# A change to a kernel

A Trainium2 kernel in Tile for eight cores. Each change is traced through the code before it is run; then its result is given, and at the end why.

## The inputs

From the reference program:

~~~python
kernel_name = 'mk_xattn_ffn_d1_seqx_r4_1e1269'
~~~

The reference program's inputs, by name, type and shape, before any split over the cores:

~~~text
x: bfloat16 [4, 512, 512]
ctx_512: bfloat16 [4, 512, 128]
L0_xattn_W0: bfloat16 [8, 128, 64]
L0_xattn_a_self0: bfloat16 [8, 64]
L0_xattn_a_neigh0: bfloat16 [8, 64]
L0_xattn_b0: bfloat16 [8, 64]
L0_xattn_W1: bfloat16 [8, 512, 64]
L0_xattn_a_self1: bfloat16 [8, 64]
L0_xattn_a_neigh1: bfloat16 [8, 64]
L0_xattn_b1: bfloat16 [8, 64]
L0_ffn_gate_up_proj: bfloat16 [4, 512, 1024]
L0_ffn_down_proj: bfloat16 [4, 512, 512]
~~~

## The kernel

This version passes the check below. Lines that stand in the diff are not repeated here, as marked.

~~~python
from concourse import bass, mybir
from concourse.libnrt import (
    TRN2_NUM_CORES_PER_NODE,
    PhysicalAddress,
    get_dma_mask_from_physical,
    logical_to_physical_core_id,
)
from concourse.masks import make_identity
BF = mybir.dt.bfloat16
F32 = mybir.dt.float32
ALU = mybir.AluOpType
ACTF = mybir.ActivationFunctionType
ENG = mybir.EngineType
H = 8
O = 64
MASKV = -10000000000.0
def input_shard_spec():
    pair = ("core_a", "core_b")
    return {"x": (pair, "hbm", None), "ctx_512": (pair, None, None)}
def _route(arm, dst_rank):
    logical = arm.logical
    target = logical - logical % 8 + dst_rank
    phys = logical_to_physical_core_id(target, arm.node_id_4, trn_type="TRN2")
    mask = get_dma_mask_from_physical(arm.pa.phys, phys)
    return PhysicalAddress.from_phys(phys), mask
def kernel(tc, ins, outs):
    nc = tc.nc
    PE, ACT, DVE, POOL, SP = nc.tensor, nc.scalar, nc.vector, nc.gpsimd, nc.sync
    ins = {k: v[tuple(slice(None) for _ in v.shape)] for k, v in ins.items()}
    x, ctx, out = ins["x"], ins["ctx_512"], outs[0]
    out = out[tuple(slice(None) for _ in out.shape)]
    with (
        tc.sbuf_pool(name="const", bufs=1) as cp,
        tc.sbuf_pool(name="work", bufs=2) as wp,
        tc.psum_pool(name="big", bufs=2) as pb,
        tc.psum_pool(name="tp", bufs=2) as pt,
        tc.psum_pool(name="acc", bufs=2) as pa,
    ):
        hT = cp.tile([128, 2, 4, 128], BF, name="hT")
# ... lines 40 to 64 stand in the diff
            for k in range(2):
                SP.dma_start(xm[0:64, :, k, :], xv[0][:, :, bass.ds((own, oth)[k], 256)])
                ACT.dma_start(xm[64:128, :, k, :], xv[1][:, :, bass.ds((owna, otha)[k], 256)])
            brow = cp.tile([128, 2, 512], BF, name="brow")
            DVE.memset(brow[:], 0.0)
            for l in range(2):
                SP.dma_start(
                    brow[0:1, l, :], ins["L0_xattn_b%d" % l].rearrange("h o -> (h o)").unsqueeze(0)
                )
            W1 = cp.tile([128, 4, H, O], BF, name="W1")
            for kc in range(4):
                SP.dma_start(
                    W1[:, kc],
# ... lines 78 to 85 stand in the diff
                SP.dma_start(
                    Wgu[:, e], ins["L0_ffn_gate_up_proj"][e].rearrange("(k p) d -> p k d", p=128)
                )
                SP.dma_start(
                    Wd[:, e], ins["L0_ffn_down_proj"][e].rearrange("(k p) d -> p k d", p=128)
                )
            wa0 = cp.tile([128, 128], BF, name="wa0")
            POOL.memset(wa0[:], 0.0)
            pm = cp.tile([128, 4], F32, name="pm")
# ... lines 95 to 103 stand in the diff
                for c in range(4):
# ... lines 105 to 115 stand in the diff
            aT = cp.tile([128, 32], BF, name="aT")
            DVE.tensor_copy(aT[:], aT_ps[:])
            A = [cp.tile([128, 4, 16], BF, name="A%d" % l) for l in range(2)]
            for l in range(2):
                DVE.tensor_tensor(
                    A[l][:],
                    amask[:].rearrange("p c s h -> p c (s h)"),
# ... lines 123 to 274 stand in the diff
                for arm in tc.SwitchCoreId([ENG.Pool], n=4 * TRN2_NUM_CORES_PER_NODE):
                    r = arm.logical % 8
                    to, mask = _route(arm, r ^ 1)
                    cc.remote_dma(
                        hTm[:, b], hT[:, b], remote_sem=cc.sems[b],
# ... lines 280 to 315 stand in the diff
                    xn[:], x2[:, b, :], mv2[:, 0:1], rstd2[:], op0=ALU.subtract, op1=ALU.mult
                )
# ... lines 318 to 367 stand in the diff
    return get_dma_mask_from_physical(src, arm.pa.phys)
~~~

## The check

Each version is built for the chip and then run in the instruction-level simulator with its race detector on. The run must end, and the outputs must be finite and agree with the reference within bounds. A version can fail by a data race, a semaphore race, a deadlock, NaN or inf, wrong values, a read of memory that it has not written, or a refusal by the build. The simulator fills memory that was never written with NaN and refuses most reads of bytes that still belong to an earlier tile. Tile gives a tile its slot at its first write; tiles of one tag take their slots in the order in which the code first writes them, while other ready work may be reordered; a deadlock over slots is found when the kernel is built.

## Change 1, to the kernel above

~~~diff
--- before.py
+++ after.py
@@ -40,25 +40,27 @@
         hTm = cp.tile([128, 2, 4, 128], BF, name="hTm")
         gath = cp.tile([128, 8, 2, 512], BF, name="gath")
         with tc.collective(
-            replica_groups=[list(range(8))], shared_outs=[hTm[:], gath[:]], sems=4
-        ) as cc:
+            replica_groups=[list(range(8))], shared_outs=[hTm[:], gath[:]], sems=5
+        ) as cc, tc.manual_schedule(engines={ENG.PE, ENG.Activation, ENG.DVE}):
             ident = cp.tile([128, 128], BF, name="ident")
             make_identity(nc, ident[:])
             hf = SP.snap(SP.partition_id() % 2)
             own, oth = hf * 256, 256 - hf * 256
             hfa = ACT.snap(ACT.partition_id() % 2)
             owna, otha = hfa * 256, 256 - hfa * 256
+            a_nat = cp.tile([32, 2, O], BF, name="a_nat")
+            W0 = cp.tile([128, H, O], BF, name="W0")
+            ACT.dma_start(W0[:], ins["L0_xattn_W0"].rearrange("h f o -> f h o"))
+            for k, nm in enumerate(("a_self0", "a_neigh0")):
+                ACT.dma_start(a_nat[8 * k : 8 * k + 8, 0, :], ins["L0_xattn_" + nm])
             ctx_sb = cp.tile([128, 4, 128], BF, name="ctx_sb")
             for k, off in ((0, own), (1, oth)):
                 SP.dma_start(
                     ctx_sb[64 * k : 64 * k + 64, :, :],
                     ctx[0, bass.ds(off, 256), :].rearrange("(g q) f -> g q f", q=4),
                 )
-            W0 = cp.tile([128, H, O], BF, name="W0")
-            ACT.dma_start(W0[:], ins["L0_xattn_W0"].rearrange("h f o -> f h o"))
-            a_nat = cp.tile([32, 2, O], BF, name="a_nat")
-            for k, nm in enumerate(("a_self0", "a_neigh0", "a_self1", "a_neigh1")):
-                POOL.dma_start(a_nat[8 * k : 8 * k + 8, 0, :], ins["L0_xattn_" + nm])
+            for k, nm in enumerate(("a_self1", "a_neigh1")):
+                ACT.dma_start(a_nat[16 + 8 * k : 24 + 8 * k, 0, :], ins["L0_xattn_" + nm])
             xm = cp.tile([128, 2, 2, 256], BF, name="xm")
             x_nat = cp.tile([128, 2, 512], BF, name="x_nat")
             xv = x[0].rearrange("(g b e) c -> e g b c", b=2, e=2)
@@ -78,8 +80,7 @@
                     ins["L0_xattn_W1"][:, 128 * kc : 128 * kc + 128, :].rearrange("h f o -> f h o"),
                 )
             for e2 in range(2):
-                ps = slice(64 * e2, 64 * e2 + 64)
-                SP.dma_start(x_nat[ps, :, :], xv[e2])
+                SP.dma_start(x_nat[64 * e2 : 64 * e2 + 64, :, :], xv[e2])
             Wgu = cp.tile([128, 4, 4, 1024], BF, name="Wgu")
             Wd = cp.tile([128, 4, 4, 512], BF, name="Wd")
             for e in range(4):
@@ -95,9 +96,6 @@
             POOL.memset(pm[:], 0.0)
             for lo, c, val in ((32, 0, 0.2), (0, 1, 1.0), (0, 2, 0.2), (32, 3, 1.0)):
                 POOL.memset(pm[lo : lo + 8, c : c + 1], val)
-            dmask = cp.tile([128, 8], BF, name="dmask")
-            DVE.tensor_tensor(dmask[:], ident[:, 0:8], ident[:, 32:40], op=ALU.add)
-            first = ident[:, 0:1].to_broadcast([128, 128])
             amask = cp.tile([128, 4, 2, 8], BF, name="amask")
             POOL.memset(amask[:], 0.0)
             for h2 in range(2):
@@ -105,11 +103,204 @@
                     POOL.memset(amask[64 * h2 : 64 * h2 + 64, c, :, 2 * c + h2], 1.0)
             mhalf = cp.tile([128, 2], F32, name="mhalf")
             POOL.memset(mhalf[:], -0.5)
+            feat = [cp.tile([128, 4, H, O + 1], BF, name="feat%d" % l) for l in range(2)]
+            POOL.memset(feat[0][:, :, :, O : O + 1], 1.0)
             wa1 = cp.tile([128, 4, 128], BF, name="wa1")
             POOL.memset(wa1[:], 0.0)
-            feat = [cp.tile([128, 4, H, O + 1], BF, name="feat%d" % l) for l in range(2)]
-            for l in range(2):
-                POOL.memset(feat[l][:, :, :, O : O + 1], 1.0)
+            POOL.memset(feat[1][:, :, :, O : O + 1], 1.0)
+            dmask = cp.tile([128, 8], BF, name="dmask")
+            DVE.tensor_tensor(dmask[:], ident[:, 0:8], ident[:, 32:40], op=ALU.add)
+            first = ident[:, 0:1].to_broadcast([128, 128])
+            def wt(W, evac):
+                WT_ps = pt.tile([128, 4, 128], BF, name="WT_ps", tag="tp")
+                for c in range(4):
+                    PE.transpose(
+                        WT_ps[:, c, :], W[:, 2 * c : 2 * c + 2, :].rearrange("p h o -> p (h o)"), ident[:]
+                    )
+                WT = wp.tile([128, 4, 128], BF, name="WT")
+                evac(WT[:], WT_ps[:])
+                return WT
+            def times_a(WT, l, wa, evac):
+                wa_ps = pt.tile([128, 16], F32, name="wa_ps", tag="tp")
+                for c in range(4):
+                    PE.matmul(wa_ps[:], WT[:, c, :], A[l][:, c, :], start=c == 0, stop=c == 3)
+                evac(
+                    wa[:, 0:64].rearrange("p (s k) -> p s k", s=2)[:, :, 0:8],
+                    wa_ps[:].rearrange("p (s k) -> p s k", s=2),
+                )
+            def rstd_of(mv, name):
+                rstd = cp.tile([128, 1], F32, name=name + "_rstd")
+                ve = cp.tile([128, 1], F32, name=name + "_ve")
+                DVE.tensor_scalar(ve[:], mv[:, 1:2], 1e-5, None, op0=ALU.add)
+                POOL.tensor_tensor(rstd[:], ve[:], mhalf[:, 0:1], op=ALU.pow)
+                return rstd
+            M = cp.tile([128, 2, 512], F32, name="M")
+            def mask_stats(b):
+                st = wp.tile([128, 6], F32, name="ln1_st")
+                mv = wp.tile([128, 2], F32, name="ln1_mv")
+                DVE.bn_stats(st[:], xm[:, b].rearrange("p k c -> p (k c)"))
+                DVE.bn_aggr(mv[:], st[:])
+                return mv, rstd_of(mv, "ln1_%d" % b)
+            def mask(b, mv, rstd, eng):
+                ma = wp.tile([128, 1], F32, name="ma")
+                mb = wp.tile([128, 1], F32, name="mb")
+                DVE.tensor_scalar(ma[:], rstd[:], -MASKV, None, op0=ALU.mult)
+                DVE.scalar_tensor_tensor(mb[:], mv[:, 0:1], -1.0, ma[:], op0=ALU.mult, op1=ALU.mult)
+                DVE.tensor_scalar(mb[:], mb[:], MASKV, None, op0=ALU.add)
+                for k in range(2):
+                    eng.tensor_scalar(
+                        M[:, b, 256 * k : 256 * k + 256].rearrange("p (q g) -> p g q", q=4),
+                        xm[:, b, k, :].rearrange("p (g q) -> p g q", q=4),
+                        ma[:], mb[:], op0=ALU.mult, op1=ALU.add,
+                    )
+            def project(l, jc, pieces):
+                f_ps = pt.tile([128, 512], F32, name="f_ps", tag="tp")
+                for k, (wgt, mv) in enumerate(pieces):
+                    PE.matmul(f_ps[:], wgt, mv, start=k == 0, stop=False)
+                PE.matmul(f_ps[:], first, brow[:, l, :], start=False, stop=True)
+                ACT.copy(feat[l][:, jc, :, 0:O], f_ps[:].rearrange("p (h o) -> p h o", h=H))
+            rhs = [cp.tile([128, 512], BF, name="rhs%d" % l) for l in range(2)]
+            lhs = [cp.tile([128, 2, H, 128], BF, name="lhs%d" % l) for l in range(2)]
+            sb = [cp.tile([128, 2, 128], BF, name="sb%d" % l) for l in range(2)]
+            def make_rhs(l, c0, r_ps, eng=DVE):
+                n = r_ps.shape[-1]
+                dst = rhs[l][:, c0 : c0 + n]
+                if eng is ACT:
+                    ACT.activation(dst, r_ps, ACTF.Identity, bias=pm[:, 1:2], scale=pm[:, 0:1])
+                else:
+                    DVE.tensor_scalar(dst, r_ps, pm[:, 0:1], pm[:, 1:2], op0=ALU.mult, op1=ALU.add)
+            def make_sb(l, b, r_ps):
+                DVE.tensor_scalar(
+                    sb[l][:, b, :], r_ps, pm[:, 2:3], pm[:, 3:4], op0=ALU.mult, op1=ALU.add
+                )
+            def make_lhs(l, b, h0, h1, eng):
+                eng.tensor_tensor(
+                    lhs[l][:, b, h0:h1, :],
+                    sb[l][:, b, :].unsqueeze(1).to_broadcast([128, h1 - h0, 128]),
+                    dmask[:, h0:h1].unsqueeze(2).to_broadcast([128, h1 - h0, 128]),
+                    op=ALU.mult,
+                )
+            class Attention:
+                def __init__(self, l, out):
+                    self.l, self.out = l, out
+                    self.zt, self.Rt, self.pt_, self.ot, self.pTs, self.pTp, self.vx = {}, {}, {}, {}, {}, {}, {}
+                def z(self, i):
+                    b, hp = divmod(i, 4)
+                    z_ps = self.zt[i] = pb.tile([128, 2, 512], F32, name="z_ps", tag="big")
+                    for k in range(2):
+                        PE.matmul(
+                            z_ps[:, k, :], lhs[self.l][:, b, 2 * hp + k, :], rhs[self.l][:],
+                            start=True, stop=True,
+                        )
+                def relu(self, i):
+                    R = self.Rt[i] = wp.tile([128, 2, 512], BF, name="R", bufs=2)
+                    ACT.activation(R[:], self.zt[i][:], ACTF.Relu, scale=4.0)
+                def add(self, i):
+                    for k in range(2):
+                        PE.matmul(
+                            self.zt[i][:, k, :], ident[:], self.Rt[i][:, k, :],
+                            start=False, stop=True, skip_group_check=True,
+                        )
+                def soft(self, i, k):
+                    ne = wp.tile([128, 512], F32, name="ne", bufs=4)
+                    nm = wp.tile([128, 1], F32, name="nm", bufs=6)
+                    DVE.tensor_tensor_reduce(
+                        ne[:], self.zt[i][:, k, :], M[:, i // 4, :], scale=-1.0, scalar=3.0e38,
+                        op0=ALU.add, op1=ALU.min, accum_out=nm[:],
+                    )
+                    p = self.pt_[i, k] = wp.tile([128, 512], BF, name="p", bufs=4)
+                    ACT.activation(p[:], ne[:], ACTF.Exp, bias=nm[:], scale=-1.0)
+                def trans(self, i, k):
+                    if k == 0:
+                        self.pTp[i] = pt.tile([128, 2, 4, 128], BF, name="pT_ps", tag="tp")
+                        self.pTs[i] = wp.tile([128, 2, 4, 128], BF, name="pT", bufs=2)
+                    for jc in range(4):
+                        PE.transpose(
+                            self.pTp[i][:, k, jc, :], self.pt_[i, k][:, 128 * jc : 128 * jc + 128], ident[:]
+                        )
+                def evac(self, i, ks=slice(0, 2)):
+                    DVE.tensor_copy(self.pTs[i][:, ks], self.pTp[i][:, ks])
+                def mul(self, i, k):
+                    if i % 2 == 0 and k == 0:
+                        self.ot[i // 2] = pa.tile([128, 4, O + 1], F32, name="o_ps", tag="acc")
+                    h = 2 * (i % 4) + k
+                    for jc in range(4):
+                        PE.matmul(
+                            self.ot[i // 2][:, h % 4, :], self.pTs[i][:, k, jc, :],
+                            feat[self.l][:, jc, h, :], start=jc == 0, stop=jc == 3,
+                        )
+                def norm(self, i, n):
+                    o = self.ot[i // 2][:, 2 * (i % 2) : 2 * (i % 2) + 2 * n]
+                    rinv = wp.tile([128, 4], F32, name="rinv")[:, 0 : 2 * n]
+                    v = wp.tile([128, 4, O], F32, name="v")[:, 0 : 2 * n]
+                    ex = wp.tile([128, 4, O], F32, name="ex")[:, 0 : 2 * n]
+                    DVE.reciprocal(rinv, o[:, :, O])
+                    DVE.tensor_tensor(
+                        v, o[:, :, 0:O], rinv.unsqueeze(2).to_broadcast([128, 2 * n, O]), op=ALU.mult
+                    )
+                    self.vx[i] = (v, ex)
+                def expo(self, i):
+                    v, ex = self.vx[i]
+                    ACT.activation(ex, v, ACTF.Exp)
+                def elu(self, i, n):
+                    v, ex = self.vx[i]
+                    self.out(i // 4, slice(2 * (i % 4), 2 * (i % 4) + 2 * n), v, ex)
+                def start(self):
+                    self.z(0)
+                    self.relu(0)
+                    self.z(1)
+                    self.add(0)
+                def step(self, i, fill=lambda where: None):
+                    if i + 1 < 8:
+                        self.relu(i + 1)
+                    self.soft(i, 0)
+                    fill("a")
+                    self.soft(i, 1)
+                    if i >= 1:
+                        self.trans(i - 1, 1)
+                    if i >= 2:
+                        self.mul(i - 2, 0)
+                        self.mul(i - 2, 1)
+                    if i + 1 < 8:
+                        self.add(i + 1)
+                    if i >= 1:
+                        self.evac(i - 1)
+                    if i >= 3 and i % 2 == 1:
+                        self.norm(i - 3, 2)
+                        self.expo(i - 3)
+                    if i >= 4 and i % 2 == 0:
+                        self.elu(i - 4, 2)
+                    fill("b")
+                    if i + 2 < 8:
+                        self.z(i + 2)
+                    self.trans(i, 0)
+                    fill("c")
+                def drain(self, fill=lambda where: None):
+                    self.evac(7, slice(0, 1))
+                    self.mul(6, 0)
+                    self.mul(6, 1)
+                    self.trans(7, 1)
+                    self.elu(4, 2)
+                    self.norm(6, 1)
+                    self.expo(6)
+                    self.evac(7, slice(1, 2))
+                    self.mul(7, 0)
+                    self.mul(7, 1)
+                    self.elu(6, 1)
+                    fill("a")
+                    self.norm(7, 1)
+                    self.expo(7)
+                    fill("b")
+                    self.elu(7, 1)
+            cT_ps = pt.tile([128, 4, 128], BF, name="cT_ps", tag="tp")
+            for q in range(4):
+                PE.transpose(cT_ps[:, q, :], ctx_sb[:, q, :], ident[:])
+            ctxT = cp.tile([128, 2, 4, 64], BF, name="ctxT")
+            DVE.tensor_copy(
+                ctxT[:].rearrange("p t q g -> p q t g"),
+                cT_ps[:].rearrange("p q (t g) -> p q t g", t=2),
+            )
+            WT0 = wt(W0, ACT.copy)
             DVE.tensor_copy(a_nat[:, 1, :], a_nat[:, 0, :])
             aT_ps = pt.tile([128, 32], BF, name="aT_ps", tag="tp")
             PE.transpose(aT_ps[:], a_nat[:].rearrange("p d o -> p (d o)"), ident[0:32, 0:32])
@@ -123,152 +314,35 @@
                     aT[:, 16 * l : 16 * l + 16].unsqueeze(1).to_broadcast([128, 4, 16]),
                     op=ALU.mult,
                 )
-            def w_times_a(W, l, wa, evac):
-                WT_ps = pt.tile([128, 4, 128], BF, name="WT_ps", tag="tp")
-                for c in range(4):
-                    PE.transpose(
-                        WT_ps[:, c, :], W[:, 2 * c : 2 * c + 2, :].rearrange("p h o -> p (h o)"), ident[:]
-                    )
-                WT = wp.tile([128, 4, 128], BF, name="WT")
-                evac(WT[:], WT_ps[:])
-                wa_ps = pt.tile([128, 16], F32, name="wa_ps", tag="tp")
-                for c in range(4):
-                    PE.matmul(wa_ps[:], WT[:, c, :], A[l][:, c, :], start=c == 0, stop=c == 3)
-                evac(
-                    wa[:, 0:64].rearrange("p (s k) -> p s k", s=2)[:, :, 0:8],
-                    wa_ps[:].rearrange("p (s k) -> p s k", s=2),
-                )
-            cT_ps = pt.tile([128, 4, 128], BF, name="cT_ps", tag="tp")
-            for q in range(4):
-                PE.transpose(cT_ps[:, q, :], ctx_sb[:, q, :], ident[:])
-            ctxT = cp.tile([128, 2, 4, 64], BF, name="ctxT")
-            DVE.tensor_copy(
-                ctxT[:].rearrange("p t q g -> p q t g"),
-                cT_ps[:].rearrange("p q (t g) -> p q t g", t=2),
-            )
-            w_times_a(W0, 0, wa0[:], DVE.tensor_copy)
-            def rstd_of(mv, name):
-                rstd = cp.tile([128, 1], F32, name=name + "_rstd")
-                ve = cp.tile([128, 1], F32, name=name + "_ve")
-                DVE.tensor_scalar(ve[:], mv[:, 1:2], 1e-5, None, op0=ALU.add)
-                POOL.tensor_tensor(rstd[:], ve[:], mhalf[:, 0:1], op=ALU.pow)
-                return rstd
-            M = cp.tile([128, 2, 512], F32, name="M")
-            for b in range(2):
-                st = wp.tile([128, 6], F32, name="ln1_st")
-                mv = wp.tile([128, 2], F32, name="ln1_mv")
-                DVE.bn_stats(st[:], xm[:, b].rearrange("p k c -> p (k c)"))
-                DVE.bn_aggr(mv[:], st[:])
-                rstd = rstd_of(mv, "ln1_%d" % b)
-                ma = wp.tile([128, 1], F32, name="ma")
-                mb = wp.tile([128, 1], F32, name="mb")
-                DVE.tensor_scalar(ma[:], rstd[:], -MASKV, None, op0=ALU.mult)
-                DVE.scalar_tensor_tensor(mb[:], mv[:, 0:1], -1.0, ma[:], op0=ALU.mult, op1=ALU.mult)
-                DVE.tensor_scalar(mb[:], mb[:], MASKV, None, op0=ALU.add)
-                for k in range(2):
-                    (DVE if b == 0 else POOL).tensor_scalar(
-                        M[:, b, 256 * k : 256 * k + 256].rearrange("p (q g) -> p g q", q=4),
-                        xm[:, b, k, :].rearrange("p (g q) -> p g q", q=4),
-                        ma[:], mb[:], op0=ALU.mult, op1=ALU.add,
-                    )
-            def project(l, jc, pieces):
-                f_ps = pb.tile([128, 512], F32, name="f_ps", tag="big")
-                for k, (wt, mv) in enumerate(pieces):
-                    PE.matmul(f_ps[:], wt, mv, start=k == 0, stop=False)
-                PE.matmul(f_ps[:], first, brow[:, l, :], start=False, stop=True)
-                ACT.copy(feat[l][:, jc, :, 0:O], f_ps[:].rearrange("p (h o) -> p h o", h=H))
-            def scores(l, rows):
-                rhs = cp.tile([128, 512], BF, name="rhs%d" % l)
-                lhs = cp.tile([128, 2, H, 128], BF, name="lhs%d" % l)
-                sb = cp.tile([128, 2, 128], BF, name="sb%d" % l)
-                for t in range(2):
-                    r_ps = rows(t)
-                    if t == 0:
-                        DVE.tensor_scalar(
-                            sb[:].rearrange("p b i -> p (b i)"), r_ps, pm[:, 2:3], pm[:, 3:4],
-                            op0=ALU.mult, op1=ALU.add,
-                        )
-                        for b, eng in ((0, DVE), (1, POOL)):
-                            for g in range(2):
-                                eng.tensor_tensor(
-                                    lhs[:, b, 4 * g : 4 * g + 4, :],
-                                    sb[:, b, :].unsqueeze(1).to_broadcast([128, 4, 128]),
-                                    dmask[:, 4 * g : 4 * g + 4].unsqueeze(2).to_broadcast([128, 4, 128]),
-                                    op=ALU.mult,
-                                )
-                    DVE.tensor_scalar(
-                        rhs[:, 256 * t : 256 * t + 256], r_ps, pm[:, 0:1], pm[:, 1:2],
-                        op0=ALU.mult, op1=ALU.add,
-                    )
-                return lhs, rhs
-            def attend(l, b, lhs, rhs, emit):
-                for hp in range(4):
-                    z_ps = pb.tile([128, 2, 512], F32, name="z_ps", tag="big")
-                    for k in range(2):
-                        PE.matmul(
-                            z_ps[:, k, :], lhs[:, b, 2 * hp + k, :], rhs[:], start=True, stop=True
-                        )
-                    R = wp.tile([128, 2, 512], BF, name="R", bufs=3)
-                    ACT.activation(R[:], z_ps[:], ACTF.Relu, scale=4.0)
-                    for k in range(2):
-                        PE.matmul(
-                            z_ps[:, k, :], ident[:], R[:, k, :],
-                            start=False, stop=True, skip_group_check=True,
-                        )
-                    pT_ps = pt.tile([128, 2, 4, 128], BF, name="pT_ps", tag="tp")
-                    pT = wp.tile([128, 2, 4, 128], BF, name="pT", bufs=3)
-                    if hp % 2 == 0:
-                        o_ps = pa.tile([128, 4, O + 1], F32, name="o_ps", tag="acc")
-                    for k in range(2):
-                        h = 2 * hp + k
-                        ne = wp.tile([128, 512], F32, name="ne", bufs=4)
-                        nm = wp.tile([128, 1], F32, name="nm", bufs=6)
-                        DVE.tensor_tensor_reduce(
-                            ne[:], z_ps[:, k, :], M[:, b, :], scale=-1.0, scalar=3.0e38,
-                            op0=ALU.add, op1=ALU.min, accum_out=nm[:],
-                        )
-                        p = wp.tile([128, 512], BF, name="p", bufs=4)
-                        ACT.activation(p[:], ne[:], ACTF.Exp, bias=nm[:], scale=-1.0)
-                        for jc in range(4):
-                            PE.transpose(pT_ps[:, k, jc, :], p[:, 128 * jc : 128 * jc + 128], ident[:])
-                    DVE.tensor_copy(pT[:], pT_ps[:])
-                    for k in range(2):
-                        h = 2 * hp + k
-                        for jc in range(4):
-                            PE.matmul(
-                                o_ps[:, h % 4, :], pT[:, k, jc, :], feat[l][:, jc, h, :],
-                                start=jc == 0, stop=jc == 3,
-                            )
-                    if hp % 2 == 1:
-                        rinv = wp.tile([128, 4], F32, name="rinv")
-                        DVE.reciprocal(rinv[:], o_ps[:, :, O])
-                        v = wp.tile([128, 4, O], F32, name="v")
-                        DVE.tensor_tensor(
-                            v[:], o_ps[:, :, 0:O], rinv[:].unsqueeze(2).to_broadcast([128, 4, O]),
-                            op=ALU.mult,
-                        )
-                        ex = wp.tile([128, 4, O], F32, name="ex")
-                        ACT.activation(ex[:], v[:], ACTF.Exp)
-                        DVE.tensor_scalar(ex[:], ex[:], 1.0, -1.0, op0=ALU.min, op1=ALU.add)
-                        emit(hp // 2, v, ex)
+            times_a(WT0, 0, wa0[:], DVE.tensor_copy)
             cflat = ctxT[:].rearrange("p t q g -> p (t q g)")
             W0f = W0[:].rearrange("p h o -> p (h o)")
-            def rows0(t):
-                r_ps = pt.tile([128, 256], F32, name="r_ps", tag="tp")
-                PE.matmul(r_ps[:], wa0[:], cflat[:, 256 * t : 256 * t + 256], start=True, stop=True)
-                return r_ps[:]
-            lhs0, rhs0 = scores(0, rows0)
+            r_ps = pb.tile([128, 512], F32, name="r_ps", tag="big")
+            PE.matmul(r_ps[:], wa0[:], cflat, start=True, stop=True)
+            make_sb(0, 0, r_ps[:, 0:128])
+            make_rhs(0, 0, r_ps[:], ACT)
+            make_lhs(0, 0, 0, 2, DVE)
+            mv_0, rstd_0 = mask_stats(0)
+            make_lhs(0, 0, 2, 4, DVE)
+            make_sb(0, 1, r_ps[:, 128:256])
+            make_lhs(0, 0, 4, 8, POOL)
+            mask(0, mv_0, rstd_0, DVE)
+            mv_1, rstd_1 = mask_stats(1)
+            make_lhs(0, 1, 0, 4, POOL)
+            make_lhs(0, 1, 4, 8, POOL)
+            hb = [cp.tile([128, H, O], BF, name="hb%d" % b) for b in range(2)]
+            def out0(b, hs, v, ex):
+                DVE.tensor_scalar(ex, ex, 1.0, -1.0, op0=ALU.min, op1=ALU.add)
+                DVE.tensor_tensor(hb[b][:, hs, :], v, ex, op=ALU.max)
+            at0 = Attention(0, out0)
+            at0.start()
             for jc in range(4):
                 project(0, jc, [(cflat[:, 128 * jc : 128 * jc + 128], W0f)])
-            for kc in range(4):
-                w_times_a(W1[:, kc], 1, wa1[:, kc, :], ACT.copy)
-            for b in range(2):
-                hb = wp.tile([128, 2, 4, O], BF, name="hb")
-                def emit0(half, v, ex):
-                    DVE.tensor_tensor(hb[:, half], v[:], ex[:], op=ALU.max)
-                attend(0, b, lhs0, rhs0, emit0)
+            hh = (hT, hTm)
+            W1f = [W1[:, kc].rearrange("p h o -> p (h o)") for kc in range(4)]
+            def send_h(b):
                 hT_ps = pt.tile([128, 4, 128], BF, name="hT_ps", tag="tp")
-                hflat = hb[:].rearrange("p a h o -> p (a h o)")
+                hflat = hb[b][:].rearrange("p h o -> p (h o)")
                 for kc in range(4):
                     PE.transpose(hT_ps[:, kc, :], hflat[:, 128 * kc : 128 * kc + 128], ident[:])
                 DVE.tensor_copy(hT[:, b], hT_ps[:])
@@ -280,36 +354,65 @@
                         pid=to.pnc, routing_id=to.rid, dma_engine_mask=mask,
                     )
                 cc.wait_inc(cc.sems[b], 16, acquire=[hTm[:, b]])
-            hh = (hT, hTm)
-            W1f = [W1[:, kc].rearrange("p h o -> p (h o)") for kc in range(4)]
-            def rows1(t):
-                r_ps = pt.tile([128, 256], F32, name="r_ps", tag="tp")
-                for b in range(2):
-                    for kc in range(4):
-                        PE.matmul(
-                            r_ps[:, 128 * b : 128 * b + 128], wa1[:, kc, :], hh[t][:, b, kc, :],
-                            start=kc == 0, stop=kc == 3,
-                        )
-                return r_ps[:]
-            lhs1, rhs1 = scores(1, rows1)
-            for b in range(2):
-                for t in range(2):
-                    project(1, 2 * t + b, [(hh[t][:, b, kc, :], W1f[kc]) for kc in range(4)])
+            def rows1(t, b):
+                r_ps = pt.tile([128, 128], F32, name="r_ps1", tag="tp")
+                for kc in range(4):
+                    PE.matmul(
+                        r_ps[:], wa1[:, kc, :], hh[t][:, b, kc, :], start=kc == 0, stop=kc == 3
+                    )
+                if t == 0:
+                    make_sb(1, b, r_ps[:])
+                make_rhs(1, 256 * t + 128 * b, r_ps[:])
+            def feat1(t, b):
+                project(1, 2 * t + b, [(hh[t][:, b, kc, :], W1f[kc]) for kc in range(4)])
+            WT1 = {}
+            def fill0(i):
+                def fill(where):
+                    if where == "c" and i < 4:
+                        WT1[i] = wt(W1[:, i], DVE.tensor_copy if i else ACT.copy)
+                        times_a(WT1[i], 1, wa1[:, i, :], DVE.tensor_copy)
+                    if where == "b" and i == 0:
+                        mask(1, mv_1, rstd_1, POOL)
+                    if where == "c" and i == 6:
+                        send_h(0)
+                    if where == "c" and i == 7:
+                        rows1(0, 0)
+                        make_lhs(1, 0, 0, 4, POOL)
+                        make_lhs(1, 0, 4, 8, POOL)
+                return fill
+            for i in range(8):
+                at0.step(i, fill0(i))
+            def drain0(where):
+                if where == "a":
+                    feat1(0, 0)
+                    rows1(1, 0)
+                if where == "b":
+                    feat1(1, 0)
+            at0.drain(drain0)
+            send_h(1)
+            rows1(0, 1)
+            feat1(0, 1)
+            make_lhs(1, 1, 0, 4, POOL)
+            make_lhs(1, 1, 4, 8, POOL)
+            rows1(1, 1)
             x2 = cp.tile([128, 2, 512], F32, name="x2")
+            xm1 = cp.tile([128, 2, 512], F32, name="xm1")
             obuf = cp.tile([128, 2, 512], BF, name="obuf")
+            st2 = cp.tile([128, 2, 4, 6], F32, name="st2")
             ov = out.rearrange("b (hf g bl e) c -> e bl g (b hf) c", hf=2, bl=2, e=2)
-            for b in range(2):
-                st2 = wp.tile([128, 2, 6], F32, name="st2")
-                def emit1(half, v, ex):
-                    cols = slice(256 * half, 256 * half + 256)
-                    DVE.tensor_tensor(v[:], v[:], ex[:], op=ALU.max)
-                    DVE.tensor_tensor(
-                        x2[:, b, cols], v[:].rearrange("p h o -> p (h o)"), x_nat[:, b, cols], op=ALU.add
-                    )
-                    DVE.bn_stats(st2[:, half, :], x2[:, b, cols])
-                attend(1, b, lhs1, rhs1, emit1)
+            def out1(b, hs, v, ex):
+                cols = slice(64 * hs.start, 64 * hs.stop)
+                vf = v.rearrange("p h o -> p (h o)")
+                ef = ex.rearrange("p h o -> p (h o)")
+                DVE.tensor_tensor(vf, vf, x_nat[:, b, cols], op=ALU.add)
+                DVE.scalar_tensor_tensor(ef, ef, 1.0, xm1[:, b, cols], op0=ALU.min, op1=ALU.add)
+                DVE.tensor_tensor(x2[:, b, cols], vf, ef, op=ALU.max)
+                for q in range(hs.start // 2, hs.stop // 2):
+                    DVE.bn_stats(st2[:, b, q, :], x2[:, b, 128 * q : 128 * q + 128])
+            xT, yp = {}, {}
+            def ffn_norm(b):
                 mv2 = wp.tile([128, 2], F32, name="mv2")
-                DVE.bn_aggr(mv2[:], st2[:].rearrange("p a s -> p (a s)"))
+                DVE.bn_aggr(mv2[:], st2[:, b].rearrange("p a s -> p (a s)"))
                 rstd2 = rstd_of(mv2, "ln2_%d" % b)
                 xn = wp.tile([128, 512], BF, name="xn")
                 DVE.tensor_scalar(
@@ -318,50 +421,84 @@
                 xT_ps = pt.tile([128, 4, 128], BF, name="xT_ps", tag="tp")
                 for kc in range(4):
                     PE.transpose(xT_ps[:, kc, :], xn[:, 128 * kc : 128 * kc + 128], ident[:])
-                xT = wp.tile([128, 4, 128], BF, name="xT")
-                DVE.tensor_copy(xT[:], xT_ps[:])
-                y_ps = pa.tile([128, 512], F32, name="y_ps", tag="acc")
-                for e2 in range(2):
-                    e = 2 * b + e2
-                    g_ps = pb.tile([128, 8, 64], F32, name="g_ps", tag="big")
-                    for d in range(8):
-                        for kc in range(4):
-                            PE.matmul(
-                                g_ps[:, d, :],
-                                Wgu[:, e, kc, 128 * d : 128 * d + 128],
-                                xT[:, kc, 64 * e2 : 64 * e2 + 64],
-                                start=kc == 0, stop=kc == 3,
-                            )
-                    th = wp.tile([128, 4, 64], F32, name="th")
-                    ACT.activation(th[:], g_ps[:, 0:4, :], ACTF.Tanh, scale=0.5)
-                    DVE.scalar_tensor_tensor(
-                        th[:], th[:], 1.0, g_ps[:, 0:4, :], op0=ALU.add, op1=ALU.mult
-                    )
-                    it = wp.tile([128, 4, 64], BF, name="it")
-                    DVE.scalar_tensor_tensor(
-                        it[:], th[:], 0.5, g_ps[:, 4:8, :], op0=ALU.mult, op1=ALU.mult
-                    )
+                xT[b] = wp.tile([128, 4, 128], BF, name="xT")
+                DVE.tensor_copy(xT[b][:], xT_ps[:])
+            def ffn_up(b, e2):
+                e = 2 * b + e2
+                g_ps = pt.tile([128, 8, 64], F32, name="g_ps", tag="tp")
+                for d in range(8):
                     for kc in range(4):
                         PE.matmul(
-                            y_ps[64 * e2 : 64 * e2 + 64, :], it[:, kc, :], Wd[:, e, kc, :],
+                            g_ps[:, d, :],
+                            Wgu[:, e, kc, 128 * d : 128 * d + 128],
+                            xT[b][:, kc, 64 * e2 : 64 * e2 + 64],
                             start=kc == 0, stop=kc == 3,
                         )
-                DVE.tensor_tensor(obuf[:, b, :], y_ps[:], x2[:, b, :], op=ALU.add)
+                th = wp.tile([128, 4, 64], F32, name="th")
+                ACT.activation(th[:], g_ps[:, 0:4, :], ACTF.Tanh, scale=0.5)
+                DVE.scalar_tensor_tensor(
+                    th[:], th[:], 1.0, g_ps[:, 0:4, :], op0=ALU.add, op1=ALU.mult
+                )
+                it = wp.tile([128, 4, 64], BF, name="it")
+                DVE.scalar_tensor_tensor(
+                    it[:], th[:], 0.5, g_ps[:, 4:8, :], op0=ALU.mult, op1=ALU.mult
+                )
+                return it
+            def ffn_down(b, e2, it):
+                e = 2 * b + e2
+                ps = slice(64 * e2, 64 * e2 + 64)
+                if e2 == 0:
+                    yp[b] = pa.tile([128, 512], F32, name="y_ps", tag="acc")
+                for kc in range(4):
+                    PE.matmul(
+                        yp[b][ps, :], it[:, kc, :], Wd[:, e, kc, :], start=kc == 0, stop=kc == 3
+                    )
+                DVE.tensor_tensor(obuf[ps, b, :], yp[b][ps, :], x2[ps, b, :], op=ALU.add)
+            def gather(piece, b, es):
+                ps = slice(64 * es[0], 64 * es[-1] + 64)
+                sem = cc.sems[2 + piece]
                 for arm in tc.SwitchCoreId([ENG.Pool, ENG.SP], n=4 * TRN2_NUM_CORES_PER_NODE):
                     r = arm.logical % 8
                     if r == 0:
+                        for e2 in es:
+                            hs = slice(64 * e2, 64 * e2 + 64)
+                            SP.dma_start(ov[e2, b][:, 0:1], obuf[hs, b : b + 1, :])
                         total = sum(bin(_route_mask(arm, s)).count("1") for s in range(1, 8))
-                        cc.wait_inc(cc.sems[2 + b], total, acquire=[gath[:, :, b, :]])
-                        for e2 in range(2):
-                            ps = slice(64 * e2, 64 * e2 + 64)
-                            SP.dma_start(ov[e2, b][:, 0:1], obuf[ps, b : b + 1, :])
-                            SP.dma_start(ov[e2, b][:, 1:8], gath[ps, 1:8, b, :])
+                        cc.wait_inc(sem, total, acquire=[gath[ps, :, b, :]])
+                        for e2 in es:
+                            hs = slice(64 * e2, 64 * e2 + 64)
+                            SP.dma_start(ov[e2, b][:, 1:8], gath[hs, 1:8, b, :])
                     else:
                         to, mask = _route(arm, 0)
                         cc.remote_dma(
-                            gath[:, r, b, :], obuf[:, b, :], remote_sem=cc.sems[2 + b],
+                            gath[ps, r, b, :], obuf[ps, b, :], remote_sem=sem,
                             pid=to.pnc, routing_id=to.rid, dma_engine_mask=mask,
                         )
+            at1 = Attention(1, out1)
+            POOL.tensor_scalar(xm1[:], x_nat[:], 1.0, -1.0, op0=ALU.mult, op1=ALU.add)
+            at1.start()
+            feat1(1, 1)
+            def fill1(i):
+                def fill(where):
+                    if where == "c" and i == 6:
+                        ffn_norm(0)
+                return fill
+            for i in range(8):
+                at1.step(i, fill1(i))
+            def drain1(where):
+                if where == "a":
+                    its = [ffn_up(0, e2) for e2 in range(2)]
+                    drain1.its = its
+                if where == "b":
+                    for e2 in range(2):
+                        ffn_down(0, e2, drain1.its[e2])
+            at1.drain(drain1)
+            gather(0, 0, (0, 1))
+            ffn_norm(1)
+            its = [ffn_up(1, e2) for e2 in range(2)]
+            for e2 in range(2):
+                ffn_down(1, e2, its[e2])
+                gather(1 + e2, 1, (e2,))
 def _route_mask(arm, src_rank):
     base = arm.logical - arm.logical % 8
     src = logical_to_physical_core_id(base + src_rank, arm.node_id_4, trn_type="TRN2")
~~~

### Trace

1. Hunks in order.
 - The collective gets `sems=5` and `tc.manual_schedule` over PE, Activation and DVE. The a_nat and W0 loads move to the ACT queue.
 - The `ps` name goes from the x_nat load. dmask and the feat ones-columns move. Helpers and `class Attention` are added (tags big, tp, acc; work tiles R, ne, nm, p, pT, rinv, v, ex).
 - f_ps and g_ps move from tag big to tp. r_ps of layer 0 becomes one [128,512] tile in big.
 - `attend` becomes a software pipeline with fills and a drain. hb, st2 and xm1 become const tiles.
 - The gather becomes three pieces on sems 2, 3 and 4, the last two of 64 partitions.

2. PSUM size. big is [128,2,512] F32, 4 KiB, 2 banks, times 2 buffers = 4 banks. In tp, f_ps is 512*4 = 2048 B, g_ps 8*64*4 = 2048 B and pT_ps 2*4*128*2 = 2048 B: one bank each, 2 in all. acc is 2 banks. The total is 8 of 8.

3. a_nat rows. `8 * k` gives 0:8 and 8:16; `16 + 8 * k : 24 + 8 * k` gives 16:24 and 24:32. All 32 rows are written before `DVE.tensor_copy(a_nat[:, 1, :], a_nat[:, 0, :])`, in the former name order.

4. Can in-order PE, ACT and DVE lock over tp before the loop? First writes run cT_ps, WT_ps, aT_ps, wa_ps. aT_ps takes cT_ps's slot after the ctxT copy. wa_ps needs WT_ps released by `ACT.copy`, which waits only for its transposes. The DVE copy of ctxT precedes the a_nat copy. No circle forms.

5. big at the start: r_ps, z(0), z(1). z(1) needs r_ps free; its readers are make_sb(0,0), make_rhs on ACT and make_sb(0,1) on DVE, none behind z(1). z(0) reads heads 0 and 1 of lhs and z(1) heads 2 and 3, both written by DVE. Heads 4 to 7 come from POOL.

6. Step 0. ACT issues relu(1), and z(1) is already ahead on PE. soft(0,0) and soft(0,1) read z(0) after add(0), then z(2) takes its slot. `trans(0, 0)` takes one tp slot, held until evac(0) in step 1. Fill "c" then writes WT_ps and wa_ps. Does wa_ps wait for pT_ps(0), whose release lies behind it on PE? Slots come from a free pool, so wa_ps can take the slot that WT_ps left once `evac(WT[:], WT_ps[:])` has run. That evacuation is on ACT at i = 0 and on DVE at i = 1 to 3, ahead of anything that waits on wa_ps.

7. Step 3: relu(4), soft(3), trans(2,1), mul(1), add(4), evac(2), norm(0,2), expo(0), z(5), trans(3,0). norm(0,2) reads heads 0:4 of ot[0], written by mul(0) in step 2 and mul(1) here. pT has two buffers: evac(2) reuses pT(0), read in step 2. R(4) reuses R(2), read by add(2) in step 1. For p, trans(2,1) frees p(2,1) here, so at most three of four stay live.

8. Step 7 and drain. soft(7), trans(6,1), mul(5), evac(6), norm(4), expo(4), trans(7,0). The drain evacuates half 0 of pT_ps(7), multiplies pair 6, transposes half 1 into the same bank, and evacuates it. The half-bank DVE read and PE write are ordered by bank tracking. ot[3] needs ot[1] free, which norm(2) gave in step 5. elu covers pairs 0-1, 2-3, 4-5, then 6, then 7: heads 0:4, 4:8, 0:4, 4:6 and 6:8. Nothing is missing.

9. z accumulation. `start=True` in z(i) sets the bits of its bank; add(i) has `start=False` with the ident operand and accumulates. No other start touches that bank in between, since z(i+1) lives in another slot.

10. send_h(0) in step 6 "c" reads hb[0]; elu(0) ran in step 4 and elu(2) earlier in step 6. hT_ps is the second tp tile beside pT_ps(6). rows1(1,0) reads hTm and stalls PE until the partner's send. Does the partner need anything in return? Its send needs no data but that of its own attention up to step 6, so no cross-core cycle over data appears.

11. Layer 1 operands. rows1(t,b) fills rhs at `256 * t + 128 * b` for all four pairs before `at1.start()`: columns 0, 256, 128, 384. feat1 writes jc = 2t+b; the last, feat1(1,1), precedes mul(0) of at1 on PE. wa1's four slices are done by step 3, and the first rows1 is in step 7.

12. out1 algebra: max(v + x, min(ex,1) + (x-1)) equals x + max(v, min(ex,1)-1), the old result. xm1 is written by POOL before its first use, both operands in SBUF. bn_stats: hs 0:4 gives q 0 and 1, 4:8 gives q 2 and 3, 4:6 gives 2, 6:8 gives 3. Each of four equal groups is written before bn_aggr.

13. FFN tiles. ffn_norm(0) in step 6 holds xT_ps beside pT_ps(6). Two g_ps in drain "a" come after pT_ps(7) is evacuated. y_ps(0) takes acc's slot freed by norm(4), and y_ps(1) the other after norm(7). The two y halves start at partitions 0 and 64, separate quadrants, so the second `start` does not clear the first. The DVE read of half 0 and the PE write of half 1 share a bank but not quadrants, and Tile orders them anyway. `it` has two buffers, consumed by ffn_down before the next pair.

14. Gather. Indices 2 + piece = 2, 3, 4 fit 5 semaphores, one per piece, so no increment of one piece meets another's wait. `total` sums mask bits over the seven senders. Does half the partitions change the count? The Trainium skill says how k follows the outer dimension for local DMA and that the full count means landed; it does not state a remote count. 64 divides by 16, 8, 4, 2 and 1, so such a share suits those mask sizes. remote_dma's body is not printed. Rank 0's Pool wait for piece 0 precedes rstd of ffn_norm(1), but the senders of piece 0 need nothing later from rank 0.

15. Space: xm1 adds 4096 B and st2 under 200 B; R and pT each lose one 2048 B buffer. Growth is negligible.

16. Engine rules: POOL touches SBUF only (lhs, M, xm1, pow). DVE pairs of SBUF inputs share start partitions. DVE PSUM inputs are one per instruction. ACT's make_rhs takes `pm` columns as scale and bias, and its PSUM source is legal.

17. Weighing. No certain fault was found. The riskiest place is the tp tag under fixed order, closed by `evac(WT[:], WT_ps[:])` freeing a slot before wa_ps. Next is the 64-partition remote count, covered by per-piece `cc.sems[2 + piece]` but not proved by printed lines. The forecast is that the version should pass, with deadlock the leading alternative.

Verdict before the run: it passes the check (chance of passing: 77 in 100).

### Result

The version passed the check.

## Why change 1 passed

A near version produced NaN or inf:

~~~text
concourse.bass_interp.WorkerFailure: Worker process crashed during simulation: 1 (exit code 1), 2 (exit code 1), 7 (exit code 1), 8 (exit code 1)
Worker 1 raised bass_rust.NonfiniteError: hT_ps_1217 has 32768 nan elements, 50%
(The other workers' errors are in this exception's `raised`, and on stderr.)
~~~

From that version to this one:

~~~diff
--- before.py
+++ after.py
@@ -281,4 +281,5 @@
                     self.mul(6, 1)
                     self.trans(7, 1)
+                    self.elu(4, 2)
                     self.norm(6, 1)
                     self.expo(6)
~~~

The easiest place to break is the hand-unrolled `drain`. `step` calls `self.elu(i - 4, 2)` only for even `i` from 4, so trips 4 and 6 give `elu(0, 2)` and `elu(2, 2)`. Pairs 4 and 5 would need a trip 8, which does not exist. Their `norm(4, 2)` and `expo(4)` run in step 7, but only `self.elu(4, 2)` in `drain` calls `out` for them.

In `out0` that call writes `hb[1][:, 0:4, :]`. The later calls `elu(6, 1)` and `elu(7, 1)` write heads 4:6 and 6:8.

Without the line, 4 × 64 = 256 of the 512 columns of `hb[1]` are never written. `send_h(1)` transposes `hflat` in four blocks, so `kc` 0 and 1 carry NaN: 2 × 128 × 128 = 32768 of 65536 elements. That is exactly the message's 50 percent. The message does not say which `send_h` call made `hT_ps_1217`; the count and the code make it likely `send_h(1)`.

Which columns of `hb[1]` are written comes from the code, and the check's statement supplies the NaN fill of the rest. In layer 1 the same omission would leave `x2[:, 1, 0:256]` and two groups of `st2` unwritten (not run).

On a chip. No chip run of this version is shown, and a pass in the simulator leaves that open.

The trace in hindsight. Step 8 decided it: its list "heads 0:4, 4:8, 0:4, 4:6 and 6:8" includes the third entry that the near version lacks, although step 17 ranked other places as riskier.

Step 1 is false in "The a_nat and W0 loads move to the ACT queue" as far as W0 goes: its load was an `ACT.dma_start` before the change too and only comes earlier. Only the a_nat loads change queue, from POOL to ACT.

Step 14 is false in "Rank 0's Pool wait for piece 0 precedes rstd of ffn_norm(1)". `cc.wait_inc` by default executes nothing and holds no engine; rank 0's later accesses to the `gath[ps, :, b, :]` buffers, here the `SP.dma_start` reads, wait for the count.

Step 14's remark that a 64-partition share "suits those mask sizes" rested on an unprinted `remote_dma`. The pass settles for the simulator that `total` is met, and that the fixed order does not lock over `tp`.

To carry over. When a loop is turned into a software pipeline with a separate drain, list for every stage which indices the steps and the drain call, and check that the slices written add up to the whole buffer before its reader.
